# A change to a kernel

A Trainium2 kernel in raw Bass. Each change is traced through the code before it is run; then its result is given, and at the end why.

## The inputs

From the reference program:

~~~python
kernel_name = 'mk_xattn_ffn_d2_seqx_r4_d12f69'
~~~

The reference program's inputs, by name, type and shape:

~~~text
x: float32 [8, 256, 512]
ctx_2048: float32 [8, 256, 512]
L0_xattn_time_decay: float32 [512]
L0_xattn_time_first: float32 [512]
L0_ffn_sw1: float32 [256, 512]
L0_ffn_swg: float32 [256, 512]
L0_ffn_sw2: float32 [512, 256]
L0_ffn_rw1: float32 [16, 256, 128]
L0_ffn_rwg: float32 [16, 256, 128]
L0_ffn_rw2: float32 [16, 128, 256]
L0_ffn_Wg: float32 [16, 512]
L0_ffn_Wdown: float32 [128, 512]
L0_ffn_Wup: float32 [512, 128]
L0_ffn_biases: float32 [16]
L1_xattn_Wh: float32 [4, 128, 128]
L1_xattn_wg_w: float32 [512, 512]
L1_xattn_wo_w: float32 [512, 512]
L1_xattn_gn_gamma: float32 [512]
L1_xattn_gn_beta: float32 [512]
L1_ffn_Wsh_up: float32 [2, 512, 256]
L1_ffn_Wsh_down: float32 [2, 256, 512]
L1_ffn_Wrt_up: float32 [16, 512, 256]
L1_ffn_Wrt_down: float32 [16, 256, 512]
L1_ffn_W_router: float32 [512, 16]
~~~

## The kernel

This version passes the check below. Parts that the changes do not touch are left out, as marked.

~~~python
from contextlib import ExitStack
import concourse.bass as bass
from concourse import mybir
F32 = mybir.dt.float32
F32R = mybir.dt.float32r
BF16 = mybir.dt.bfloat16
I32 = mybir.dt.int32
U32 = mybir.dt.uint32
ALU = mybir.AluOpType
ACT = mybir.ActivationFunctionType
AX_X = mybir.AxisListType.X
P = 128
B, S, D = 8, 256, 512
T = B * S
NT = T // P
GT = 4
GW = GT * P
NG = NT // GT
KD = D // P
LAT, HID, E0 = 128, 256, 16
TOP0 = 8
SCALE0 = 2.5
HJ = HID // P
E1 = 16
SLOTS = 2 * NT + E1 - 1
LN_EPS = 1e-5
NEVER = -1e38
class Ticks:
    def __init__(self, sem, base=0):
        self.sem, self.base, self.n = sem, base, 0
    def tick(self, ins):
        ins.then_inc(self.sem, 1)
        self.n += 1
        return self.base + self.n
def product(pe, out, w, x, first=True, last=True):
    pe.matmul(out, w[0], x[0], start=first, stop=False)
    pe.matmul(out, w[0], x[1], start=False, stop=False)
    return pe.matmul(out, w[1], x[0], start=False, stop=last)
def whole(ap):
    return ap.bitcast(F32)
class Memory:
    def __init__(self, nc, ctx):
        self.nc, self.ctx, self.sems = nc, ctx, []
    def sb(self, name, shape, dtype=F32):
        return self.ctx.enter_context(self.nc.sbuf_tensor(name, shape, dtype))
    def pair(self, name, shape):
        return self.sb(name + "_hi", shape, F32R), self.sb(name + "_lo", shape, F32R)
    def bank(self, name, dtype=F32):
        return self.ctx.enter_context(self.nc.psum_tensor(name, [P, 512], dtype))
    def sem(self, name):
        self.sems.append(self.ctx.enter_context(self.nc.semaphore(name)))
        return self.sems[-1]
def wait_count(eng, sem, count):
    if not isinstance(count, int) or count > 0:
        eng.wait_ge(sem, count)
# ... lines 56 to 64 left out
def mix_stage(nc, kept, io):
    C_DOWN, C_SGATE, C_SUP, C_ROUTE = 0, LAT, LAT + HID, LAT + 2 * HID
    C_ALL = C_ROUTE + P
# ... lines 68 to 74 left out
        mem = Memory(nc, ctx)
        sb, sem = mem.sb, mem.sem
        front = mem.pair("w_front", [P, KD, C_ALL])
        raw = sb("w_raw", [P, 2, C_ROUTE + E0])
        shared_down = mem.pair("w_shared_down", [P, HJ, D])
        bias = sb("gate_bias", [P, E0])
# ... lines 81 to 89 left out
        minus_half = sb("minus_half", [P, GT])
        ctx_t = sb("ctx_t", [P, KD, GW])
        stats = sb("stats", [P, 2, GT, 6])
        meanvar = sb("meanvar", [P, 2, GT, 2])
        vareps = sb("vareps", [P, 2, GT])
        rstd = sb("rstd", [P, 2, GT])
        minus_mean = sb("minus_mean", [P, 2, GT])
        offset = sb("minus_mean_rstd", [P, 2, GT])
        xn = [sb(f"xn_{which}", [P, GT, D]) for which in range(2)]
# ... lines 99 to 107 left out
        logit_t = sb("logit_t", [E0, GW])
# ... lines 109 to 112 left out
        top8 = sb("top8", [P, NT, TOP0])
# ... lines 114 to 122 left out
        norm_bank = turn_bank + y_bank
# ... lines 124 to 126 left out
        set_dve, set_pool, set_act = sem("set_by_dve"), sem("set_by_pool"), sem("set_by_act")
        stats_ready, meanvar_ready, rstd_ready, vareps_ready, offset_ready, normed, turned = (
            [sem(f"{name}_{which}") for which in range(2)]
            for name in ("stats_ready", "meanvar_ready", "rstd_ready", "vareps_ready", "offset_ready", "normed", "turned"))
# ... lines 131 to 134 left out
        hi_ready, lo_ready = sem("xnt_hi_ready"), sem("xnt_lo_ready")
# ... lines 136 to 152 left out
        def flat(ap):
            return ap.rearrange("p c t -> p (c t)")
# ... lines 155 to 560 left out
    for sem in sems:
        pool.sem_clear(sem)
def latent_moe_stage(nc, kept, io):
    HALVES = NG * HJ
    C_UP, C_GATE, C_DOWN = 0, HID, 2 * HID
    C_ALL = 2 * HID + HJ * LAT
    SPLIT_LAG, DOWN_LAG = 2, 4
    with ExitStack() as ctx:
        mem = Memory(nc, ctx)
        sb, sem = mem.sb, mem.sem
        latp = mem.pair("latent_p", [P, T])
        raw = sb("expert_raw", [P, 2, C_ALL])
# ... lines 573 to 599 left out
        def _(sp):
# ... lines 601 to 609 left out
        def _(pool):
# ... lines 611 to 627 left out
        def _(act):
# ... lines 629 to 668 left out
        def _(dve):
# ... lines 670 to 706 left out
        def _(pe):
# ... lines 708 to 745 left out
class Split:
    def __init__(self, mem, name, parts, raw=None, loaded=None):
        self.parts = parts
        self.raw = raw if raw is not None else mem.sb(name + "_raw", [P, len(parts), max(p[3] for p in parts)])
        self.first_loaded, self.rest_loaded = loaded or (mem.sem(name + "_first_loaded"), mem.sem(name + "_rest_loaded"))
        self.hi_ready, self.lo_ready = mem.sem(name + "_hi_ready"), mem.sem(name + "_lo_ready")
    def raw_part(self, n):
        _, hi, _, width = self.parts[n]
        flat = self.raw[:, n, 0:width]
        return flat.rearrange("p (k e) -> p k e", k=hi.shape[1]) if len(hi.shape) == 3 else flat
    def load(self, eng):
        for n, (src, hi, _, width) in enumerate(self.parts):
            out = self.raw_part(n) if len(src.shape) == 3 and len(hi.shape) == 3 else self.raw[:, n, 0:width]
            eng.dma_start(out, src).then_inc(self.rest_loaded if n else self.first_loaded, 16)
    def on_scalar(self, act, parts):
        for n in parts:
            if n == 0:
                act.wait_ge(self.first_loaded, 16)
            if n == 1:
                act.wait_ge(self.rest_loaded, 16 * (len(self.parts) - 1))
            act.activation(self.parts[n][1], self.raw_part(n), ACT.Copy).then_inc(self.hi_ready, 1)
    def on_pool(self, pool, parts):
        for n in parts:
            _, hi, lo, _ = self.parts[n]
            pool.wait_ge(self.hi_ready, n + 1)
            pool.tensor_tensor(lo, self.raw_part(n), whole(hi), ALU.subtract).then_inc(self.lo_ready, 1)
    def on_vector(self, dve, parts):
        for n in parts:
            _, hi, lo, _ = self.parts[n]
            dve.wait_ge(self.hi_ready, n + 1)
            dve.tensor_tensor(lo, self.raw_part(n), whole(hi), ALU.subtract).then_inc(self.lo_ready, 1)
class Norm:
    def __init__(self, mem, name, eps, passed):
        self.eps, self.passed = eps, passed
        self.stats = mem.sb(name + "_stats", [P, GT, 6])
        self.meanvar = mem.sb(name + "_meanvar", [P, GT, 2])
        self.vareps = mem.sb(name + "_vareps", [P, GT])
        self.rstd = mem.sb(name + "_rstd", [P, GT])
        self.minus_half = mem.sb(name + "_minus_half", [P, GT])
        self.stats_ready, self.meanvar_ready = mem.sem(name + "_stats_ready"), mem.sem(name + "_meanvar_ready")
        self.half_set, self.vareps_ready = mem.sem(name + "_half_set"), mem.sem(name + "_vareps_ready")
        self.rstd_ready, self.normed = mem.sem(name + "_rstd_ready"), mem.sem(name + "_normed")
    def pool_start(self, pool):
        pool.memset(self.minus_half[:, :], -0.5).then_inc(self.half_set, 1)
        pool.wait_ge(self.half_set, 1)
    def on_pool(self, pool, n):
        wait_alone(pool, self.meanvar_ready, n * GT + GT, self.passed)
        pool.tensor_scalar(self.vareps[:, :], self.meanvar[:, :, 1], self.eps, None, ALU.add).then_inc(self.vareps_ready, 1)
        pool.wait_ge(self.vareps_ready, n + 1)
        wait_count(pool, self.normed, n * GT)
        pool.tensor_tensor(self.rstd[:, :], self.vareps[:, :], self.minus_half[:, :], ALU.pow).then_inc(self.rstd_ready, 1)
    def stats_on_vector(self, dve, n, i, row):
        dve.bn_stats(self.stats[:, i, :], row).then_inc(self.stats_ready, 1)
    def meanvar_on_vector(self, dve, n, meanwhile=None):
        for i in range(GT):
            wait_alone(dve, self.stats_ready, n * GT + i + 1, self.passed)
            dve.bn_aggr(self.meanvar[:, i, :], self.stats[:, i, :]).then_inc(self.meanvar_ready, 1)
        if meanwhile is not None:
            meanwhile()
        dve.wait_ge(self.rstd_ready, n + 1)
# ... lines 806 to 811 stand in the diff
        mem = Memory(nc, ctx)
        sb, sem = mem.sb, mem.sem
        w_up, w_head, w_gate = mem.pair("w_up0", [P, D]), mem.pair("w_head", [P, D]), mem.pair("w_ogate", [P, KD, D])
        split = Split(mem, "query_w",
# ... lines 816 to 818 left out
        norm = Norm(mem, "query_norm", LN_EPS, kept.passed)
        accp = mem.pair("accp", [P, GW])
        xn = sb("xn2", [P, GT, D])
# ... lines 822 to 826 left out
        row_filled, row_added = sem("row_filled"), sem("row_added")
        turned, hi_ready, lo_ready = sem("turned2"), sem("xn2t_hi"), sem("xn2t_lo")
# ... lines 829 to 833 left out
        def _(pool):
# ... lines 835 to 843 left out
        def _(sp):
# ... lines 845 to 849 left out
        def _(act):
# ... lines 851 to 877 left out
        def _(dve):
# ... lines 879 to 904 left out
        def _(pe):
# ... lines 906 to 945 left out
def attention_stage(nc, kept, io):
    H2 = S // 2
    MASKED = S + H2
    with ExitStack() as ctx:
        mem = Memory(nc, ctx)
        sb, sem = mem.sb, mem.sem
# ... lines 952 to 979 left out
        def _(sp):
# ... lines 981 to 985 left out
        def _(pool):
# ... lines 987 to 999 left out
        def _(act):
# ... lines 1001 to 1051 left out
        def _(dve):
# ... lines 1053 to 1111 left out
        def _(pe):
# ... lines 1113 to 1153 left out
def load_shared(eng, kept, io):
    first, rest = kept.shared_loaded
    eng.dma_start(kept.shared_raw[:, 0, 0:KD * E1].rearrange("p (k e) -> p k e", k=KD),
                  io["w_router"].rearrange("(k p) e -> p k e", p=P)).then_inc(first, 16)
    for k in range(KD):
        eng.dma_start(kept.shared_raw[:, 1 + k, :], io["wsh_up"][k * P:(k + 1) * P, :]).then_inc(rest, 16)
    for j in range(2 * HID // P):
        eng.dma_start(kept.shared_raw[:, 1 + KD + j, :], io["wsh_down"][j * P:(j + 1) * P, :]).then_inc(rest, 16)
def output_stage(nc, kept, io):
    GN_EPS = 1e-3
    with ExitStack() as ctx:
        mem = Memory(nc, ctx)
        sb, sem = mem.sb, mem.sem
# ... lines 1167 to 1172 stand in the diff
        z = sb("z", [P, 2, GW])
# ... lines 1174 to 1177 left out
        turned, y_read, z_ready, z_hi, z_lo = sem("turned4"), sem("y_read"), sem("z_ready"), sem("z_hi"), sem("z_lo")
        row_filled, row_added = sem("row4_filled"), sem("row4_added")
# ... lines 1180 to 1183 left out
        def _(pool):
            norm.pool_start(pool)
            norm.on_pool(pool, 0)
            split.on_pool(pool, range(len(split.parts)))
# ... lines 1188 to 1197 stand in the diff
            split.on_scalar(act, range(len(split.parts)))
            act.wait_ge(small_loaded, 16)
            def scaled(g, c):
                n = g * KD + c
                act.wait_ge(turned, n + 1)
                wait_count(act, z_ready, n - 1)
                act.activation(yt[:, c % 2], turn_bank[c][:, :], ACT.Identity, scale=gamma_beta[:, 0, c:c + 1],
                               bias=gamma_beta[:, 1, c:c + 1]).then_inc(y_read, 1)
            def hi_part(g, slot, c):
# ... lines 1207 to 1209 left out
                act.activation(zp[slot][0][:, c], z[:, c % 2], ACT.Copy).then_inc(z_hi, 1)
            def gated(g, slot):
# ... lines 1212 to 1214 left out
                    hi_part(g, slot, c - 1)
# ... lines 1216 to 1221 stand in the diff
                for i in range(GT):
                    norm.stats_on_vector(dve, g, i, out_row(g, i))
                norm.meanvar_on_vector(dve, g, meanwhile)
                wait_count(dve, turned, g * KD)
# ... lines 1226 to 1232 left out
            def lo_part(g, slot, c):
                dve.wait_ge(z_hi, g * KD + c + 1)
                dve.tensor_tensor(zp[slot][1][:, c], z[:, c % 2], whole(zp[slot][0][:, c]), ALU.subtract).then_inc(z_lo, 1)
            def norms_and_gated(g, slot):
                if g + 1 < NG:
                    norms(g + 1, meanwhile=lambda: gate(g, 0))
                else:
                    gate(g, 0)
                for c in range(1, KD):
# ... lines 1242 to 1258 stand in the diff
                for c in range(KD):
                    wait_count(pe, y_read, (g - 1) * KD + c + 1)
                    for i in range(GT):
                        if c == 0:
                            pe.wait_ge(norm.normed, g * GT + i + 1)
                        done = pe.transpose(turn_bank[c][:, i * P:(i + 1) * P], yn[:, i, c * P:(c + 1) * P], kept.ident[:, :])
                    done.then_inc(turned, 1)
            def rows(g):
                pe.wait_ge(split.lo_ready, KD)
                for i in range(GT):
                    wait_count(pe, row_added, g * GT - GT + i + 1)
                    for k in range(KD):
                        if i == 0:
                            pe.wait_ge(z_lo, g * KD + k + 1)
                        done = product(pe, row_bank[i][:, :], [x[:, k, i * P:(i + 1) * P] for x in zp[g % 2]],
                                       [w[:, k] for w in w_out], first=(k == 0), last=(k == KD - 1))
                    done.then_inc(row_filled, 1)
# ... lines 1276 to 1280 left out
def route_stage(nc, kept, io):
    NH = 2 * HID // P
    CU, CD = KD * HID, HJ * D
    RING, SETS, BEFORE, LAST = 4, 4, 2, NG - 1
    with ExitStack() as ctx:
        mem = Memory(nc, ctx)
# ... lines 1287 to 1293 stand in the diff
        top8, index8 = sb("top8_5", [P, NT, 8]), sb("index8", [P, NT, 8], U32)
        route_gate, route_row = sb("route_gate", [P, 2, NT]), sb("route_row", [P, 2, NT], I32)
        slot_token, slot_expert, slot_place = (sb(n, [P, SLOTS], I32) for n in ("slot_token", "slot_expert", "slot_place"))
        slot_limit = sb("slot_limit", [P, E1], I32)
        expert_no, slot_no, lane_no = sb("expert_no", [P, E1]), sb("slot_no", [P, SLOTS]), sb("lane_no", [P, P])
        tile_ends, tile_no, row_no = sb("tile_ends", [P, NT + 1]), sb("tile_no", [P, NT]), sb("row_no", [P, 1])
# ... lines 1300 to 1350 stand in the diff
        member_ready, counted, ids_hot, ids_filled = sem("member_ready"), sem("counted"), sem("ids_hot"), sem("ids_filled")
# ... lines 1352 to 1364 left out
        def flat(ap):
            return ap.rearrange("p a b -> p (a b)")
        def turned_x(part, g, cols):
            if g < BEFORE:
                return xnt_early[g][part][:, :, cols]
# ... lines 1370 to 1382 stand in the diff
                    sp.wait_ge(logit_filled, g + 1)
                    sp.wait_ge(up_filled, (g + 1) * NH)
                if e == RING:
                    sp.wait_ge(planned, 1)
                if e >= RING:
                    last = sp.value_load(slot_limit[0:1, e - RING:e - RING + 1], min_val=1, max_val=SLOTS)
                    sp.wait_ge(y_ready, last)
# ... lines 1390 to 1396 left out
                sp.dma_start(out[:, j, :], kept.x[:, j, :]).then_inc(out_stored, 16)
# ... lines 1398 to 1418 stand in the diff
                    (tile_no[:, :], [[1, NT]], 0, 0), (row_no[:, :], [[1, 1]], 0, 1)):
# ... lines 1420 to 1422 left out
            pool.memset(all_ones[:, :], 1.0).then_inc(set_pool, 1)
            pool.wait_ge(set_pool, 1)
            pool.memset(keep[:, :, 0:1], 0.0)
# ... lines 1426 to 1436 stand in the diff
                pool.indirect_dma_start(rows[:, s % 2, :], None, kept.xn_dram,
# ... lines 1438 to 1444 left out
            for stored in row_stored[0] + row_stored[1]:
                pool.wait_ge(stored, 16 * NG // 2)
# ... lines 1447 to 1449 left out
            pool.wait_ge(y_stored[0], 16 * ((SLOTS + 1) // 2))
            pool.wait_ge(y_stored[1], 16 * (SLOTS // 2))
            for j in range(NT):
                fetch_back(j)
# ... lines 1454 to 1479 stand in the diff
                wait_count(act, hid_lo, n - 1)
                act.activation(hid[:, j % 2], up_bank[j % 2][:, :], ACT.Gelu).then_inc(gelu_ready, 1)
                act.wait_ge(gelu_ready, n + 1)
                if j == 0:
                    wait_count(act, row_filled, g * GT)
                act.activation(hidp[0][:, j], hid[:, j % 2], ACT.Copy).then_inc(hid_hi, 1)
# ... lines 1486 to 1493 left out
            def up_weights(s, i):
# ... lines 1495 to 1498 left out
                act.activation(w_slot[i], w_ring[:, bass.ds(place, 1), 0:CU].rearrange("p o m -> p (o m)"), ACT.Copy
                               ).then_inc(w_copied, 1)
            def hidden_and_store(s, i, more=True):
                if more:
# ... lines 1503 to 1535 stand in the diff
            hidden_and_store(1, 1)
            with act.Fori(1, SLOTS // 2) as pair:
                s = 2 * pair
                hidden_and_store(s, 0)
# ... lines 1540 to 1556 stand in the diff
                    dve.tensor_tensor(turned_x(1, g, tile_cols(i)), by_chunk(norm_bank[i][:, :]),
                                      whole(turned_x(0, g, tile_cols(i))), ALU.subtract).then_inc(lo_ready, 1)
            def split_hidden(g, chunks):
                for j in chunks:
                    dve.wait_ge(hid_hi, g * NH + j + 1)
                    dve.tensor_tensor(hidp[1][:, j], hid[:, j % 2], whole(hidp[0][:, j]), ALU.subtract).then_inc(hid_lo, 1)
            def add_rows(g, tiles):
                for i in tiles:
                    row = kept.x[:, g * GT + i, :]
                    dve.wait_ge(row_filled, g * GT + i + 1)
                    dve.tensor_tensor(row, row, row_bank[i % 2][:, :], ALU.add).then_inc(row_added, 1)
            step = Ticks(plan)
            def on(ins):
                dve.wait_ge(plan, step.tick(ins))
            def along(ap, n, axis):
                shape = list(ap.shape)
# ... lines 1573 to 1579 stand in the diff
                    dve.wait_ge(plan, last - (g + 1) * GT + 1 + j)
                    found = step.tick(dve.max_index(index8[:, j], top8[:, j], logits[:, j]))
                return found
            def shift():
                peak = top8[:, :, 0]
                dve.tensor_tensor(route_gate[:, :, :], top8[:, :, 0:2].rearrange("p j c -> p c j"), along(peak, 2, 1),
                                  ALU.subtract).then_inc(shifted, 1)
                dve.tensor_tensor(logits[:, :, :], logits[:, :, :], along(peak, E1, 2), ALU.subtract).then_inc(shifted, 1)
            def weigh():
                dve.wait_ge(exped, 2)
                on(dve.tensor_reduce(total_exp[:, :], probs[:, :, :], AX_X, ALU.add))
                on(dve.reciprocal(total_exp[:, :], total_exp[:, :]))
                on(dve.tensor_tensor(route_gate[:, :, :], route_gate[:, :, :], along(total_exp[:, :], 2, 1), ALU.mult))
            def members(g, found):
                part = slice(g * GT, (g + 1) * GT)
                dve.wait_ge(plan, found)
                on(dve.tensor_copy(choice[:, :, part], index8[:, part, 0:2].rearrange("p j c -> p c j")))
                on(dve.tensor_tensor(picked[:, :, part], along(along(expert_no[:, :], GT, 1), 2, 1),
                                     along(choice[:, :, part], E1, 3), ALU.is_equal))
                dve.tensor_tensor(member[:, part], picked[:, 0, part], picked[:, 1, part], ALU.add).then_inc(member_ready, 1)
# ... lines 1600 to 1649 left out
            def result(s, i):
                dve.wait_ge(y_filled, s + 1)
                stored = (s - i) * 8
                wait_count(dve, y_stored[i], stored)
                dve.tensor_copy(y[:, i, :], row_bank[i][:, :]).then_inc(y_ready, 1)
            def combine(tiles):
                for j in tiles:
                    i, row = j % SETS, kept.x[:, j, :]
                    dve.wait_ge(row_added, j + 1)
                    dve.wait_ge(picks_fetched[i], (j // SETS) * 32 + 32)
                    dve.scalar_tensor_tensor(row, picks[:, i, 0, :], route_gate[:, 0, j:j + 1], row,
                                             ALU.mult, ALU.add).then_inc(half, 1)
# ... lines 1662 to 1679 stand in the diff
            split_hidden(0, (3,))
            place()
            add_rows(0, (0, 1))
            dve.wait_ge(split.lo_ready, len(split.parts))
            number_lanes()
            add_rows(0, (2,))
            for stored in row_stored[0]:
                dve.wait_ge(stored, 16 * NG // 2)
# ... lines 1688 to 1692 left out
            on(dve.scalar_tensor_tensor(slot_token[:, :], plan_bank[:, SLOTS:2 * SLOTS], float(P), id_part[:, :],
                                        ALU.mult, ALU.add))
            dve.sem_inc(planned, 1)
            split_hidden(1, range(NH))
            shift()
# ... lines 1698 to 1704 stand in the diff
            turned_rows(3, 1)
            result(1, 1)
            with dve.Fori(1, SLOTS // 2 - 1) as pair:
# ... lines 1708 to 1712 left out
            turned_rows(SLOTS - 1, 0)
# ... lines 1714 to 1719 stand in the diff
                combine((1 + i,))
# ... lines 1721 to 1729 left out
        @block.tensor
# ... lines 1731 to 1759 stand in the diff
                    n = g * NH + j
                    wait_count(pe, gelu_ready, n - 1)
                    for k in range(KD):
                        done = product(pe, up_bank[j % 2][:, :], [w[:, k, j * P:(j + 1) * P] for w in w_up],
                                       [turned_x(part, g, slice(0, GW))[:, k] for part in range(2)],
                                       first=(k == 0), last=(k == KD - 1))
                    done.then_inc(up_filled, 1)
            def down_part(g, tiles=range(GT)):
                pe.wait_ge(split.lo_ready, len(split.parts))
                for i in tiles:
                    wait_count(pe, row_added, g * GT + i - 1)
                    for j in range(NH):
                        if i == 0:
                            pe.wait_ge(hid_lo, g * NH + j + 1)
                        done = product(pe, row_bank[i % 2][:, :], [h[:, j, i * P:(i + 1) * P] for h in hidp],
                                       [w[:, j] for w in w_down], first=(j == 0), last=(j == NH - 1))
# ... lines 1776 to 1782 stand in the diff
                          ).then_inc(counted, 1)
# ... lines 1784 to 1819 left out
            def step(s, i, turn_next=True, behind=True):
# ... lines 1821 to 1824 left out
                    down(s - 1, 1 - i, place_of(s - 1))
# ... lines 1826 to 1849 stand in the diff
            down_part(1, (1,))
            step(0, 0, behind=False)
            step(1, 1)
# ... lines 1853 to 1868 left out
def build(nc, io):
    kept = Kept()
    with ExitStack() as ctx:
        mem = Memory(nc, ctx)
        kept.gate_dram = nc.dram_tensor("gate_scratch", [E0, T], F32).ap()
        kept.xn_dram = nc.dram_tensor("xn_scratch", [T, D], F32).ap()
        kept.y_dram = nc.dram_tensor("y_scratch", [SLOTS * P, D], F32).ap()
        kept.passed = mem.sem("passed")
        kept.x = mem.sb("x_rows", [P, NT, D])
        kept.ident = mem.sb("ident", [P, P])
        kept.ones = mem.sb("ones", [P, P])
        with ExitStack() as latent_ctx:
# ... lines 1881 to 1883 left out
            with ExitStack() as att_ctx:
                att = Memory(nc, att_ctx)
                kept.queries = att.sb("queries", [P, KD, T])
                kept.ogate = att.sb("ogate", [P, KD, T])
                kept.head_raw, kept.ctx_raw = att.sb("head_raw", [P, D]), att.sb("ctx_raw", [P, T])
                kept.head_loaded, kept.ctx_loaded = att.sem("head_loaded"), att.sem("first_ctx_loaded")
                query_stage(nc, kept, io)
# ... lines 1891 to 1905 stand in the diff
# ... lines 1906 to 1910 left out
    turned = table.transpose(2, 0, 1)
# ... lines 1912 to 1914 left out
    def rows(x):
        return np.ascontiguousarray(x)
# ... lines 1917 to 1945 left out
    arrays, io = {}, {}
    for name, a in layouts(inputs).items():
        arrays["in_" + name] = a
        io[name] = nc.dram_tensor("in_" + name, a.shape, mybir.dt.from_np(a.dtype), kind="ExternalInput").ap()
# ... lines 1950 to 1953 left out
~~~

## The check

Each version is built for the chip and then run in the instruction-level simulator with its race detector on. The run must end, and the outputs must be finite and agree with the reference within bounds. A version can fail by a data race, a semaphore race, a deadlock, NaN or inf, wrong values, a read of memory that it has not written, or a refusal by the build. The simulator fills memory that was never written with NaN and refuses most reads of bytes that still belong to an earlier tile.

## Change 1, to the kernel above

~~~diff
--- before.py
+++ after.py
@@ -806,6 +806,42 @@
     def rows_on_vector(self, dve, i, row, out):
         dve.tensor_scalar(out, row, self.meanvar[:, i, 0:1], self.rstd[:, i:i + 1],
                           ALU.subtract, ALU.mult).then_inc(self.normed, 1)
+class RouterNorm:
+    def __init__(self, mem):
+        self.stats, self.meanvar = mem.sb("route_stats", [P, NT, 6]), mem.sb("route_meanvar", [P, NT, 2])
+        self.vareps, self.minus_mean, self.minus_half, self.rstd, self.offset = (mem.sb("route_" + n, [P, NT]) for n in (
+            "vareps", "minus_mean", "minus_half", "rstd", "offset"))
+        self.rows = mem.sb("route_rows_even", [P, GT, D])
+        self.stats_ready, self.meanvar_ready = mem.sem("route_stats_ready"), mem.sem("route_meanvar_ready")
+        self.half_set, self.vareps_ready = mem.sem("route_half_set"), mem.sem("route_vareps_ready")
+        self.rstd_ready, self.offset_ready = mem.sem("route_rstd_ready"), mem.sem("route_offset_ready")
+        self.normed = [mem.sem(f"route_normed{g}") for g in range(NG)]
+        self.row_stored = [[mem.sem(f"row5_stored{b}_{i}") for i in range(GT)] for b in range(2)]
+    def stats_on_vector(self, dve, x, tiles):
+        for n in tiles:
+            dve.bn_stats(self.stats[:, n, :], x[:, n, :]).then_inc(self.stats_ready, 1)
+    def means_on_vector(self, dve, g):
+        for n in range(g * GT, (g + 1) * GT):
+            dve.wait_ge(self.stats_ready, n + 1)
+            dve.bn_aggr(self.meanvar[:, n, :], self.stats[:, n, :]).then_inc(self.meanvar_ready, 1)
+    def pool_start(self, pool):
+        pool.memset(self.minus_half[:, :], -0.5).then_inc(self.half_set, 1)
+        pool.wait_ge(self.half_set, 1)
+    def factors_on_pool(self, pool, g):
+        part = slice(g * GT, (g + 1) * GT)
+        pool.wait_ge(self.meanvar_ready, g * GT + GT)
+        pool.tensor_scalar(self.vareps[:, part], self.meanvar[:, part, 1], LN_EPS, None, ALU.add).then_inc(self.vareps_ready, 1)
+        pool.tensor_scalar(self.minus_mean[:, part], self.meanvar[:, part, 0], -1.0, None, ALU.mult).then_inc(self.vareps_ready, 1)
+        pool.wait_ge(self.vareps_ready, 2 * g + 2)
+        pool.tensor_tensor(self.rstd[:, part], self.vareps[:, part], self.minus_half[:, part], ALU.pow).then_inc(self.rstd_ready, 1)
+        pool.wait_ge(self.rstd_ready, g + 1)
+        pool.tensor_tensor(self.offset[:, part], self.minus_mean[:, part], self.rstd[:, part], ALU.mult).then_inc(self.offset_ready, 1)
+    def row_on_scalar(self, act, x, n, out):
+        act.activation(out, x[:, n, :], ACT.Identity, scale=self.rstd[:, n:n + 1], bias=self.offset[:, n:n + 1]
+                       ).then_inc(self.normed[n // GT], 1)
+    def row_on_vector(self, dve, x, n, out):
+        dve.tensor_scalar(out, x[:, n, :], self.meanvar[:, n, 0:1], self.rstd[:, n:n + 1],
+                          ALU.subtract, ALU.mult).then_inc(self.normed[n // GT], 1)
 def query_stage(nc, kept, io):
     FILLS = 2 * KD
     with ExitStack() as ctx:
@@ -1167,6 +1203,7 @@
         w_out = mem.pair("w_out", [P, KD, D])
         split = Split(mem, "out_w", [(io["wo"][k * P:(k + 1) * P, :], w_out[0][:, k], w_out[1][:, k], D) for k in range(KD)])
         norm = Norm(mem, "out_norm", GN_EPS, kept.passed)
+        shared, router = kept.shared_split, kept.router_norm
         gamma_beta = sb("gamma_beta", [P, 2, KD])
         yn = sb("yn", [P, GT, D])
         yt = sb("yt", [P, 2, GW])
@@ -1188,10 +1225,19 @@
             norm.on_pool(pool, 1)
             with pool.Fori(2, NG) as g:
                 norm.on_pool(pool, g)
+            router.pool_start(pool)
+            router.factors_on_pool(pool, 0)
+            shared.on_pool(pool, range(3))
+            router.factors_on_pool(pool, 1)
+            shared.on_pool(pool, range(3, 1 + KD))
+            router.factors_on_pool(pool, 2)
         @block.sync
         def _(sp):
             split.load(sp)
             load_shared(sp, kept, io)
+            for i in range(GT):
+                sp.wait_ge(router.normed[0], i + 1)
+                sp.dma_start(kept.xn_dram[i * P:(i + 1) * P, :], router.rows[:, i, :]).then_inc(router.row_stored[0][i], 16)
         @block.scalar
         def _(act):
             act.dma_start(gamma_beta[:, :, :], io["gamma_beta"]).then_inc(small_loaded, 16)
@@ -1216,6 +1262,11 @@
                 hi_part(g, slot, KD - 1)
             for g in range(NG):
                 gated(g, g % 2)
+            act.wait_ge(norm.normed, NT)
+            shared.on_scalar(act, range(len(shared.parts)))
+            act.wait_ge(router.offset_ready, 1)
+            for i in range(GT):
+                router.row_on_scalar(act, kept.x, i, router.rows[:, i, :])
         @block.vector
         def _(dve):
             def norms(g, meanwhile=None):
@@ -1242,17 +1293,35 @@
                     gate(g, c)
                     lo_part(g, slot, c - 1)
                 lo_part(g, slot, KD - 1)
-            def rows(g):
-                for i in range(GT):
+            def rows(g, tiles=range(GT)):
+                for i in tiles:
                     row = kept.x[:, g * GT + i, :]
                     dve.wait_ge(row_filled, g * GT + i + 1)
                     dve.tensor_tensor(row, row, row_bank[i][:, :], ALU.add).then_inc(row_added, 1)
+            def router_stats(first, last):
+                dve.wait_ge(row_added, last + 1)
+                router.stats_on_vector(dve, kept.x, range(first, last + 1))
             norms(0)
             norms_and_gated(0, 0)
-            for g in range(1, NG):
+            for g in range(1, NG - 1):
                 norms_and_gated(g, g % 2)
                 rows(g - 1)
-            rows(NG - 1)
+            norms_and_gated(NG - 1, 1)
+            rows(NG - 2, range(3))
+            router_stats(0, 3)
+            router.means_on_vector(dve, 0)
+            rows(NG - 2, (3,))
+            router_stats(4, 6)
+            rows(NG - 1, (0,))
+            router_stats(7, 8)
+            router.means_on_vector(dve, 1)
+            rows(NG - 1, (1,))
+            router_stats(9, 11)
+            router.means_on_vector(dve, 2)
+            rows(NG - 1, (2,))
+            router_stats(12, 13)
+            rows(NG - 1, (3,))
+            dve.wait_ge(row_added, NT)
         @block.tensor
         def _(pe):
             def turns(g):
@@ -1287,7 +1356,6 @@
         sb, sem = mem.sb, mem.sem
         w_up, w_down, w_route, xnt_late, hid = kept.w_shup, kept.w_shdown, kept.w_route, kept.xnt_late, kept.hid
         hidp = mem.pair("hid5p", [P, NH, GW])
-        logit_t = sb("logit5_t", [E1, GW])
         logits = sb("logits5", [P, NT, E1])
         probs = sb("probs5", [P, NT, E1])
         total_exp = sb("total_exp", [P, NT])
@@ -1300,51 +1368,37 @@
         keep = sb("keep", [P, E1, NT])
         before_me, all_ones = sb("before_me", [P, P], BF16), sb("all_ones", [P, P], BF16)
         choice = sb("choice", [P, 2, NT])
-        picked = sb("picked", [P, 2, NT, E1])
+        picked, wide = kept.picked, kept.wide
         member = sb("member", [P, NT, E1], BF16)
         counts = sb("counts", [P, E1, NT])
         base = sb("base", [P, NT, E1])
-        wide = sb("wide", [P, SLOTS, E1])
         tiles, slot_end, slot_start = sb("tiles5", [P, E1]), sb("slot_end", [P, E1]), sb("slot_start", [P, E1])
         slot_of, slot_high = sb("slot_of", [P, SLOTS]), sb("slot_high", [P, SLOTS])
         rank, first, skip, lane = (sb(n, [P, 2, NT]) for n in ("rank", "first_slot", "skip_slots", "lane"))
         id_part = sb("id_part", [P, SLOTS])
-        stats, meanvar = sb("route_stats", [P, NT, 6]), sb("route_meanvar", [P, NT, 2])
-        vareps, minus_mean, minus_half, rstd, offset = (sb("route_" + n, [P, NT]) for n in (
-            "vareps", "minus_mean", "minus_half", "rstd", "offset"))
-        split = Split(mem, "shared_w",
-                      [(io["w_router"].rearrange("(k p) e -> p k e", p=P), w_route[0][:, :, 0:E1],
-                        w_route[1][:, :, 0:E1], KD * E1)]
-                      + [(io["wsh_up"][k * P:(k + 1) * P, :], w_up[0][:, k], w_up[1][:, k], D) for k in range(KD)]
-                      + [(io["wsh_down"][j * P:(j + 1) * P, :], w_down[0][:, j], w_down[1][:, j], D) for j in range(NH)],
-                      raw=kept.shared_raw, loaded=kept.shared_loaded)
+        split, router = kept.shared_split, kept.router_norm
+        row_stored = router.row_stored
         with ExitStack() as early_ctx:
             early = Memory(nc, early_ctx)
             xnt_early = [early.pair(f"xn3t_early{g}", [P, KD, GW]) for g in range(BEFORE)]
-            xn = early.sb("xn3", [P, 2, GT, D])
+            xn = [router.rows, early.sb("xn3_odd", [P, GT, D])]
         w_ring = sb("w_ring", [P, RING, CU + CD])
-        rows = sb("slot_rows", [P, 2, D])
         xt = [sb(f"slot_xt{i}", [P, KD, P]) for i in range(2)]
         mid_t = [sb(f"slot_mid_t{i}", [P, HJ, P]) for i in range(2)]
-        y = sb("slot_y", [P, 2, D])
+        rows, y = router.rows[:, 0:2], router.rows[:, 2:4]
         w_slot = [hid[:, :, :].rearrange("p n t -> p (n t)"), sb("slot_w_up", [P, CU])[:, :]]
         picks = kept.picks
         lane_hot = split.raw[:, 0:4, :].rearrange("p n m -> p (n m)").bitcast(BF16).rearrange("p (c j l) -> p c j l", c=2, j=NT)
-        slot_ids = xn[:, 0].rearrange("p n d -> p (n d)")[:, 0:2 * NT * SLOTS].bitcast(BF16).rearrange(
+        slot_ids = xn[0][:, :, :].rearrange("p n d -> p (n d)")[:, 0:2 * NT * SLOTS].bitcast(BF16).rearrange(
             "p (c j h s) -> p c j h s", c=2, j=NT, h=2)
         turn_bank = [mem.bank(f"turn5{i}") for i in range(2)]
         logit_bank, plan_bank = mem.bank("logit5"), mem.bank("plan5")
         up_bank = [mem.bank(f"up5{i}") for i in range(2)]
         row_bank = [mem.bank(f"row5{i}") for i in range(2)]
         norm_bank = turn_bank + row_bank
-        set_pool, pad_set = sem("set5_pool"), sem("pad5_set")
-        stats_ready, meanvar_ready, half_set = sem("route_stats_ready"), sem("route_meanvar_ready"), sem("route_half_set")
-        vareps_ready, rstd_ready, offset_ready = sem("route_vareps_ready"), sem("route_rstd_ready"), sem("route_offset_ready")
-        normed = sem("route_normed")
-        row_stored = [[sem(f"row5_stored{b}_{i}") for i in range(GT)] for b in range(2)]
+        set_pool = sem("set5_pool")
         turned, hi_ready, lo_ready = sem("turned5"), sem("xn3t_hi"), sem("xn3t_lo")
         logit_filled, logit_read = sem("logit_filled"), sem("logit_read")
-        logit_turned, logits_ready = sem("logit_turned"), sem("logits_ready")
         up_filled, gelu_ready, hid_hi, hid_lo = sem("up5_filled"), sem("gelu_ready"), sem("hid5_hi"), sem("hid5_lo")
         row_filled, row_added = sem("row5_filled"), sem("row5_added")
         shifted, exped, plan = sem("shifted"), sem("exped"), sem("plan_steps")
@@ -1370,13 +1424,15 @@
             return xnt_late[part][:, :, slice((g - BEFORE) * GW + cols.start, (g - BEFORE) * GW + cols.stop)]
         def tile_cols(i):
             return slice(i * P, (i + 1) * P)
+        def filled_logits(g):
+            return (logit_bank, plan_bank)[g % 2][:, 0:GT * E1].rearrange("p (i e) -> p i e", i=GT)
         @block.sync
         def _(sp):
             out_rows = kept.xn_dram.rearrange("(n p) d -> p n d", p=P)
-            for g in range(NG):
-                for i in range(GT):
-                    sp.wait_ge(normed, g * GT + i + 1)
-                    sp.dma_start(out_rows[:, g * GT + i, :], xn[:, g % 2, i, :]).then_inc(row_stored[g % 2][i], 16)
+            for g in range(1, NG):
+                for i in range(GT):
+                    sp.wait_ge(router.normed[g], i + 1)
+                    sp.dma_start(out_rows[:, g * GT + i, :], xn[g % 2][:, i, :]).then_inc(row_stored[g % 2][i], 16)
             for e in range(E1):
                 if e < RING and e % (RING // BEFORE) == 0:
                     g = e // (RING // BEFORE)
@@ -1398,21 +1454,6 @@
             sp.wait_ge(out_stored, 16 * NT)
         @block.gpsimd
         def _(pool):
-            def norm_factors(g):
-                part = slice(g * GT, (g + 1) * GT)
-                pool.wait_ge(meanvar_ready, g * GT + GT)
-                pool.tensor_scalar(vareps[:, part], meanvar[:, part, 1], LN_EPS, None, ALU.add).then_inc(vareps_ready, 1)
-                pool.tensor_scalar(minus_mean[:, part], meanvar[:, part, 0], -1.0, None, ALU.mult).then_inc(vareps_ready, 1)
-                pool.wait_ge(vareps_ready, 2 * g + 2)
-                pool.tensor_tensor(rstd[:, part], vareps[:, part], minus_half[:, part], ALU.pow).then_inc(rstd_ready, 1)
-                pool.wait_ge(rstd_ready, g + 1)
-                pool.tensor_tensor(offset[:, part], minus_mean[:, part], rstd[:, part], ALU.mult).then_inc(offset_ready, 1)
-            pool.memset(minus_half[:, :], -0.5).then_inc(half_set, 1)
-            for part in w_route:
-                pool.memset(part[:, :, E1:P].bitcast(F32), 0.0).then_inc(pad_set, 1)
-            pool.wait_ge(half_set, 1)
-            norm_factors(0)
-            split.on_pool(pool, range(1))
             for tile, pattern, base_value, per_partition in (
                     (expert_no[:, :], [[1, E1]], 0, 0), (slot_no[:, :], [[1, SLOTS]], 0, 0),
                     (lane_no[:, :], [[1, P]], 0, 0), (tile_ends[:, :], [[P, NT + 1]], 0, 0),
@@ -1426,11 +1467,7 @@
             pool.memset(tile_ends[:, 0:1], -1.0)
             pool.affine_select(out=before_me[:, :], in_=kept.ones[:, :], pattern=[[1, P]], compare_op=ALU.is_gt,
                                fill=0.0, base=0, channel_multiplier=-1).then_inc(set_pool, 1)
-            norm_factors(1)
-            split.on_pool(pool, range(1, 3))
-            norm_factors(2)
-            split.on_pool(pool, range(3, 1 + KD))
-            norm_factors(3)
+            router.factors_on_pool(pool, NG - 1)
             split.on_pool(pool, range(1 + KD, len(split.parts)))
             def fetch(s):
                 wait_count(pool, row_turned, s - 1)
@@ -1454,26 +1491,15 @@
         @block.scalar
         def _(act):
             def normed_x(g):
-                act.wait_ge(offset_ready, g + 1)
-                for i in range(GT):
-                    n = g * GT + i
-                    if g >= 2:
-                        act.wait_ge(turned, n - 2 * GT + 1)
-                        act.wait_ge(row_stored[g % 2][i], 16)
-                    act.activation(xn[:, g % 2, i, :], kept.x[:, n, :], ACT.Identity, scale=rstd[:, n:n + 1],
-                                   bias=offset[:, n:n + 1]).then_inc(normed, 1)
+                act.wait_ge(router.offset_ready, g + 1)
+                for i in range(GT):
+                    act.wait_ge(turned, (g - 2) * GT + i + 1)
+                    act.wait_ge(row_stored[g % 2][i], 16)
+                    router.row_on_scalar(act, kept.x, g * GT + i, xn[g % 2][:, i, :])
             def high_x(g):
                 for i in range(GT):
                     act.wait_ge(turned, g * GT + i + 1)
                     act.activation(turned_x(0, g, tile_cols(i)), by_chunk(norm_bank[i][:, :]), ACT.Copy).then_inc(hi_ready, 1)
-            def logits_copy(g):
-                act.wait_ge(logit_filled, g + 1)
-                wait_count(act, logit_turned, g)
-                act.activation(logit_t[:, :], logit_bank[0:E1, :], ACT.Copy).then_inc(logit_read, 1)
-            def turned_logits(g):
-                act.wait_ge(logit_turned, g + 1)
-                act.activation(flat(logits[:, g * GT:(g + 1) * GT, :]), plan_bank[:, g * GT * E1:(g + 1) * GT * E1], ACT.Copy
-                               ).then_inc(logits_ready, 1)
             def gelu(g, j):
                 n = g * NH + j
                 act.wait_ge(up_filled, n + 1)
@@ -1503,33 +1529,19 @@
                     up_weights(s + 1, 1 - i)
                 hidden(s, i)
                 store(s - 1, 1 - i)
-            split.on_scalar(act, range(len(split.parts)))
-            normed_x(0)
-            normed_x(1)
             high_x(0)
             normed_x(2)
             high_x(1)
             normed_x(3)
-            logits_copy(0)
             high_x(2)
-            turned_logits(0)
-            logits_copy(1)
             high_x(3)
-            turned_logits(1)
-            logits_copy(2)
-            turned_logits(2)
-            gelu(0, 0)
-            logits_copy(3)
-            turned_logits(3)
-            for j in range(1, NH):
-                gelu(0, j)
-            for j in range(NH):
-                gelu(1, j)
-            act.wait_ge(shifted, 2)
-            act.activation(flat(probs[:, :, :]), flat(logits[:, :, :]), ACT.Exp).then_inc(exped, 1)
-            act.activation(flat(route_gate[:, :, :]), flat(route_gate[:, :, :]), ACT.Exp).then_inc(exped, 1)
+            for g in range(BEFORE):
+                for j in range(NH):
+                    gelu(g, j)
             act.wait_ge(planned, 1)
             act.wait_ge(hid_lo, BEFORE * NH)
+            for stored in row_stored[1]:
+                act.wait_ge(stored, 16 * NG // 2)
             up_weights(0, 0)
             up_weights(1, 1)
             hidden(0, 0)
@@ -1540,17 +1552,18 @@
                 hidden_and_store(s + 1, 1)
             hidden_and_store(SLOTS - 1, 0, more=False)
             store(SLOTS - 1, 0)
+            act.wait_ge(shifted, 2)
+            act.activation(flat(probs[:, :, :]), flat(logits[:, :, :]), ACT.Exp).then_inc(exped, 1)
+            act.activation(flat(route_gate[:, :, :]), flat(route_gate[:, :, :]), ACT.Exp).then_inc(exped, 1)
             for g in range(BEFORE, NG):
                 for j in range(NH):
                     gelu(g, j)
         @block.vector
         def _(dve):
-            def x_stats(g):
-                for n in range(g * GT, (g + 1) * GT):
-                    dve.bn_stats(stats[:, n, :], kept.x[:, n, :]).then_inc(stats_ready, 1)
-                for n in range(g * GT, (g + 1) * GT):
-                    dve.wait_ge(stats_ready, n + 1)
-                    dve.bn_aggr(meanvar[:, n, :], stats[:, n, :]).then_inc(meanvar_ready, 1)
+            def normed_x(g):
+                dve.wait_ge(router.rstd_ready, g + 1)
+                for i in range(GT):
+                    router.row_on_vector(dve, kept.x, g * GT + i, xn[g % 2][:, i, :])
             def low_x(g):
                 for i in range(GT):
                     dve.wait_ge(hi_ready, g * GT + i + 1)
@@ -1573,7 +1586,9 @@
                 shape.insert(axis, n)
                 return ap.unsqueeze(axis).to_broadcast(shape)
             def best(g):
-                dve.wait_ge(logits_ready, g + 1)
+                dve.wait_ge(logit_filled, g + 1)
+                dve.tensor_copy(logits[:, g * GT:(g + 1) * GT, :], filled_logits(g)).then_inc(logit_read, 1)
+                dve.wait_ge(logit_read, g + 1)
                 for j in range(g * GT, (g + 1) * GT):
                     last = step.tick(dve.max(top8[:, j], logits[:, j]))
                 for j in range(g * GT, (g + 1) * GT):
@@ -1662,18 +1677,19 @@
                     dve.wait_ge(half, j + 1)
                     dve.scalar_tensor_tensor(row, picks[:, i, 1, :], route_gate[:, 1, j:j + 1], row,
                                              ALU.mult, ALU.add).then_inc(added, 1)
-            for g in range(NG):
-                x_stats(g)
+            router.stats_on_vector(dve, kept.x, range(NT - 2, NT))
+            router.means_on_vector(dve, NG - 1)
+            normed_x(1)
             low_x(0)
             low_x(1)
+            dve.wait_ge(set_pool, 2)
+            members(0, best(0))
             low_x(2)
-            members(0, best(0))
+            members(1, best(1))
             low_x(3)
-            members(1, best(1))
             members(2, best(2))
-            split_hidden(0, (0,))
             members(3, best(3))
-            split_hidden(0, (1,))
+            split_hidden(0, (0, 1))
             plan_rows()
             split_hidden(0, (2,))
             plan_tiles()
@@ -1698,7 +1714,6 @@
             add_rows(1, (0,))
             turned_rows(0, 0)
             add_rows(1, (1,))
-            weigh()
             turned_rows(1, 1)
             turned_rows(2, 0)
             result(0, 0)
@@ -1714,6 +1729,7 @@
             for s in range(SLOTS - 3, SLOTS):
                 result(s, s % 2)
             add_rows(1, (2, 3))
+            weigh()
             combine((0,))
             for i in range(GT):
                 split_hidden(2, (i,))
@@ -1731,29 +1747,20 @@
         def _(pe):
             def x_turns(g):
                 for i in range(GT):
-                    pe.wait_ge(normed, g * GT + i + 1)
+                    pe.wait_ge(router.normed[g], i + 1)
                     wait_count(pe, lo_ready, (g - 1) * GT + i + 1)
                     for c in range(KD):
-                        done = pe.transpose(norm_bank[i][:, c * P:(c + 1) * P], xn[:, g % 2, i, c * P:(c + 1) * P],
+                        done = pe.transpose(norm_bank[i][:, c * P:(c + 1) * P], xn[g % 2][:, i, c * P:(c + 1) * P],
                                             kept.ident[:, :])
                     done.then_inc(turned, 1)
             def logits_part(g):
-                pe.wait_ge(lo_ready, g * GT + GT)
-                pe.wait_ge(split.lo_ready, 1)
-                pe.wait_ge(pad_set, 2)
-                wait_count(pe, logit_read, g)
-                for k in range(KD):
-                    done = product(pe, logit_bank[:, :], [w[:, k] for w in w_route],
-                                   [turned_x(part, g, slice(0, GW))[:, k] for part in range(2)],
-                                   first=(k == 0), last=(k == KD - 1))
+                wait_count(pe, logit_read, g - 1)
+                for i in range(GT):
+                    pe.wait_ge(lo_ready, g * GT + i + 1)
+                    for k in range(KD):
+                        done = product(pe, filled_logits(g)[:, i], [turned_x(part, g, tile_cols(i))[:, k] for part in range(2)],
+                                       [w[:, k] for w in w_route], first=(k == 0), last=(k == KD - 1))
                 done.then_inc(logit_filled, 1)
-            def turn_logits(g):
-                pe.wait_ge(logit_read, g + 1)
-                for i in range(GT):
-                    n = g * GT + i
-                    done = pe.transpose(plan_bank[:, n * E1:(n + 1) * E1], logit_t[:, i * P:(i + 1) * P],
-                                        kept.ident[0:E1, 0:E1])
-                done.then_inc(logit_turned, 1)
             def up_part(g, chunks=range(NH)):
                 pe.wait_ge(split.lo_ready, 1 + KD)
                 for j in chunks:
@@ -1776,7 +1783,6 @@
                     done.then_inc(row_filled, 1)
             def count_members():
                 pe.wait_ge(member_ready, NG)
-                pe.wait_ge(logits_ready, NG)
                 pe.wait_ge(set_pool, 2)
                 pe.matmul(plan_bank[:, 0:NT * E1], before_me[:, :], flat(member[:, :, :]), start=True, stop=True)
                 pe.matmul(plan_bank[:, NT * E1:2 * NT * E1], all_ones[:, :], flat(member[:, :, :]), start=True, stop=True
@@ -1826,24 +1832,18 @@
             x_turns(0)
             x_turns(1)
             logits_part(0)
+            x_turns(2)
+            logits_part(1)
+            x_turns(3)
+            logits_part(2)
+            logits_part(3)
             up_part(0, (0,))
-            x_turns(2)
-            turn_logits(0)
-            logits_part(1)
-            up_part(0, (1,))
-            x_turns(3)
-            turn_logits(1)
-            logits_part(2)
-            turn_logits(2)
-            logits_part(3)
-            turn_logits(3)
-            up_part(0, (2,))
             count_members()
-            up_part(0, (3,))
+            up_part(0, (1, 2, 3))
             down_part(0)
-            up_part(1, (0, 1, 2))
+            up_part(1, (0,))
             sum_ids()
-            up_part(1, (3,))
+            up_part(1, (1, 2, 3))
             down_part(1, (0,))
             pe.wait_ge(planned, 1)
             turn(0, 0)
@@ -1891,15 +1891,26 @@
                 attention_stage(nc, kept, io)
         with ExitStack() as route_ctx:
             route = Memory(nc, route_ctx)
+            kept.w_route = route.pair("w_route", [P, KD, E1])
             kept.w_shup, kept.w_shdown = route.pair("w_shup", [P, KD, D]), route.pair("w_shdown", [P, KD, D])
             kept.xnt_late = route.pair("xn3t_late", [P, KD, T // 2])
             kept.hid = route.sb("hid5", [P, 2, GW])
-            kept.w_route = route.pair("w_route", [P, KD, P])
+            kept.wide = route.sb("wide", [P, SLOTS, E1])
+            kept.picked = route.sb("picked", [P, 2, NT, E1])
             with ExitStack() as raw_ctx:
                 kept.shared_raw = Memory(nc, raw_ctx).sb("shared_w_raw", [P, 1 + 2 * KD, D])
             kept.picks = route.sb("picks", [P, 4, 2, D])
             kept.shared_rest = route.sb("shared_w_rest", [P, D])
             kept.shared_loaded = route.sem("shared_w_first_loaded"), route.sem("shared_w_rest_loaded")
+            kept.shared_split = Split(
+                route, "shared_w",
+                [(io["w_router"].rearrange("(k p) e -> p k e", p=P), kept.w_route[0][:, :, :], kept.w_route[1][:, :, :],
+                  KD * E1)]
+                + [(io["wsh_up"][k * P:(k + 1) * P, :], kept.w_shup[0][:, k], kept.w_shup[1][:, k], D) for k in range(KD)]
+                + [(io["wsh_down"][j * P:(j + 1) * P, :], kept.w_shdown[0][:, j], kept.w_shdown[1][:, j], D)
+                   for j in range(2 * HID // P)],
+                raw=kept.shared_raw, loaded=kept.shared_loaded)
+            kept.router_norm = RouterNorm(route)
             output_stage(nc, kept, io)
             route_stage(nc, kept, io)
 def decay_mask():
~~~

### Trace

1. Hunks in order.
 - New `RouterNorm`: SBUF statistics, `rows` [P,4,512], its own semaphores, `normed` per group, `row_stored` per parity and tile.
 - `output_stage`: Pool gains factors 0–2 and shared lo parts 0–4. SP stores group 0. ACT gains all shared hi parts and rows 0–3. DVE gains statistics for tiles 0–13.
 - `route_stage`: `logit_t`, `pad_set`, `logit_turned` and `logits_ready` go. `xn[0]` becomes `router.rows`; `rows` and `y` become its halves.
 - Logits are made token-major, alternating `logit_bank` and `plan_bank`, and copied by DVE. `normed_x(1)` moves to DVE. Exp and `weigh` move late, and PE is reordered.
 - `build`: `w_route` becomes [P,KD,16] and comes first; `wide` and `picked` precede the raw weights; the split and the router live in `route`.

2. Statistics in the output stage. After the loop, `rows(0)` and `rows(1)` give `row_added` 8, and `rows(NG - 2, range(3))` gives 11. `router_stats(0, 3)` waits 4. Then 12 against a wait of 7, 13 against 9, 14 against 12, 15 against 14. Each wait covers the row being read, and each is reachable. Means 0, 1 and 2 need statistics up to tiles 3, 7 and 11, which are issued first. Tiles 14–15 and mean 3 run in the route stage. Every `bn_aggr` waits `stats_ready` n+1.

3. Does the output stage hang? Pool `factors_on_pool(0)` needs `meanvar_ready` 4, from DVE, which waits on no router work. `shared.on_pool(range(3))` needs `hi_ready` 3 from ACT after `act.wait_ge(norm.normed, NT)`; 16 normalised rows meet that. Part 1 waits `16 * (len(self.parts) - 1)` = 128, and `load_shared` issues 4+4 such DMAs. ACT then needs `offset_ready` 1, which Pool gives before it waits for any shared part. No cycle.

4. ACT now writes `w_shup` and `w_shdown` during the output stage. Could those bytes still hold attention results? The source of `out_row` is not printed. If it lies in freed attention memory, `norm.normed` 16 follows every row read. The gate products are finished too, since ACT has run every `gated` and its last `hi_part` before this point. Pool's lo writes wait on ACT's hi.

5. Space in the output stage, bytes per partition. Kept: 32768+512+512 = 33792. Route: `w_route` 512, shared weights 32768, `xnt_late` 32768, `hid` 4096, `wide` 3008, `picked` 2048, raw 18432 (`picks` 16384 and `shared_rest` 2048 reuse exactly that), router 8192+384+128+320 = 9024; sum 102656. Stage: `w_out` 16384, raw 8192, `yn` 8192, `yt` 4096, `z` 4096, norm 176, `gamma_beta` 32, and `zp`, if it is two pairs of [P,KD,GW], 32768; sum 73936. Total 210384 against about 208 KiB, the usable figure in the Trainium skill's SBUF page. It fits by about 2,400, with the unseen declaration of `zp` as the assumption. In the route stage `logit_t` goes and the late overlay shrinks.

6. The logits matmul: stationary is a [128,128] slice of `turned_x`, moving is `w_route[:, k]` [128,16], output [128,16] in one bank. Both are F32R pairs, matching `product`. Does start on tile i+1 damage tile i in the same bank? The Trainium skill's PSUM page says the first matmul clears bits, not data, and tile i's group has finished. Columns 0–63 survive.

7. Bank reuse. g=2 waits `logit_read` 1 and g=3 waits 2, so each waits for the copy out of its own bank. `count_members` overwrites `plan_bank` after `member_ready` 4; DVE reaches that only after `best(3)` waits `logit_read` 4. The removed `logits_ready` wait is covered.

8. Removed waits in `logits_part`: `split.lo_ready, 1` and `pad_set`. There is no padding now. Part 0 of the router weights is split in the previous stage, on ACT and Pool. PE relies on the stage boundary, whose code is left out; the old kernel likewise had DVE read `kept.x` in route with no wait after output's adds. `expert_no` reaches DVE through the new `dve.wait_ge(set_pool, 2)`: `all_ones` and `affine_select` give the two increments, after the iota instructions on Pool.

9. Front of the route stage, checked for a cycle. PE: turns 0, turns 1, logits 0, turns 2, logits 1, turns 3, logits 2, logits 3. Turns 2 needs `lo_ready` 8 and `normed[2]`; ACT gives that after `turned` 1–4 and `row_stored[0][i]` 16. DVE does `low_x(0)` and `low_x(1)`, then `best(0)` needs `logit_filled` 1, before PE's turns 2. Turns 3 needs `lo_ready` 12, from `low_x(2)`, which follows `best(0)` only. Logits 3 needs `low_x(3)` and `logit_read` 2. All advance.

10. Middle. PE needs `member_ready` 4 before up chunk 1; DVE produces it before `split_hidden(0, (0, 1))`, which needs chunks 0 and 1. Chunk n=4 needs `gelu_ready` 3. `sum_ids` now precedes chunks 5–7, a smaller demand ahead of `planned`. Late Exp: ACT needs `shifted` 2, made right after `planned`; `weigh` needs `exped` 2, and DVE has issued every `result` by then. ACT's later `gelu(2, 0)` needs `row_filled` 8, which the adds before `weigh` allow. No cycle shows in printed lines.

11. Overlays. `w_ring` is 32768 bytes, exactly the two early pairs, guarded by `logit_filled` and `up_filled`. `xt`, `mid_t` and most of `slot_w_up` now cover `xn3_odd` (8192). ACT's first `slot_w_up` write covers part of `xn3_odd`; the added loop over `row_stored[1]` waiting 32 orders it after the stores of group 3. DVE's `xt` follows a fetched row, and Pool waits for all `row_stored` at 32 (fetch order partly left out).

12. `slot_ids` takes 1504 of 2048 words in `router.rows`, so it overlaps `rows` and `y[0]`. Slot fetches need `slot_token`, and `result` follows `planned`; `planned` follows the read of `plan_bank`, so PE has finished reading `slot_ids`. `row_stored[0]` at 32 precedes its write.

13. Semaphores: each `normed[g]` has a single incrementing engine (DVE only for 1), and `row_stored` is one per slot, with the second store ordered behind a wait for the first.

14. No fault follows from the printed lines. The riskiest access looks to be ACT's `slot_w_up` write over `xn3_odd`, ordered by `act.wait_ge(stored, 16 * NG // 2)`. Remaining doubt lies with the stage boundary, the tight space and omitted lines. The version is expected to pass.

Verdict before the run: it passes the check (chance of passing: 77 in 100).

### Result

The version passed the check. It also gave the right result on a Trainium2 chip.

## Why change 1 passed

A near version failed with a data race:

~~~text
RaceCondition: Single-core race (core 0)
READ(ogate) without proper synchronization with prior op WRITE(shared_w_raw) that updates shared_w_first_loaded to 16, but this READ only waited on shared_w_first_loaded >= 0. The prior op is SDMA packets on HWDGE queue of SP (qSPDynamicHW) engines 0,1,2,3,4,5,6,7,8,9,10,11,12,13,14,15 (#57 on engine 0).
Prior Instruction I-5135 :  SP DMACopy out=[dt.float32@shared_w_raw_set:[[4608, 128], [16, 4], [1, 16]]] in=[dt.float32@in_w_router_set:[[16, 128], [2048, 4], [1, 16]]] queue=qSPDynamicHW mode=Copy oob_is_err=True cce_op=AluOpType.bypass single_packet=False ant_dge_precooked=True  update:S[shared_w_first_loaded]+=16
[cut]
~~~

From that version to this one (the hunks that bear on the fault; 7 others are left out):

~~~diff
--- before.py
+++ after.py
@@ -1369,9 +1369,8 @@
         before_me, all_ones = sb("before_me", [P, P], BF16), sb("all_ones", [P, P], BF16)
         choice = sb("choice", [P, 2, NT])
-        picked = sb("picked", [P, 2, NT, E1])
+        picked, wide = kept.picked, kept.wide
         member = sb("member", [P, NT, E1], BF16)
         counts = sb("counts", [P, E1, NT])
         base = sb("base", [P, NT, E1])
-        wide = sb("wide", [P, SLOTS, E1])
         tiles, slot_end, slot_start = sb("tiles5", [P, E1]), sb("slot_end", [P, E1]), sb("slot_start", [P, E1])
         slot_of, slot_high = sb("slot_of", [P, SLOTS]), sb("slot_high", [P, SLOTS])
@@ -1893,4 +1896,6 @@
             kept.xnt_late = route.pair("xn3t_late", [P, KD, T // 2])
             kept.hid = route.sb("hid5", [P, 2, GW])
+            kept.wide = route.sb("wide", [P, SLOTS, E1])
+            kept.picked = route.sb("picked", [P, 2, NT, E1])
             with ExitStack() as raw_ctx:
                 kept.shared_raw = Memory(nc, raw_ctx).sb("shared_w_raw", [P, 1 + 2 * KD, D])
~~~

The fragile place is where `shared_w_raw` lands. `load_shared` starts right after `split.load(sp)` in the output stage and waits for nothing, so its bytes must not be ones that the stage still reads.

In the passing kernel before, the buffers ahead of it took 32768 (shared weights) + 32768 (`xnt_late`) + 4096 (`hid`) + 4096 (`w_route` at width P) = 73728 bytes per partition. Here `w_route` is E1 wide and takes 512. Without more, the raw buffer would start at 70144, 3584 bytes lower. The near version did that, with `wide` and `picked` still allocated inside `route_stage`. Its message names the write of the router weights into `shared_w_raw`, and a read of `ogate` that waited only for `shared_w_first_loaded >= 0`.

The lines `kept.wide = route.sb("wide", [P, SLOTS, E1])` and `kept.picked = ...` add 3008 + 2048 bytes ahead of it, so it starts at 75200, above the old 73728. Those spacers are first written in the route stage.

The reader is likely the output stage's `gate`; its body and the allocations before `att_ctx` are left out. The rule comes from the message: a write into bytes another instruction still reads needs proper synchronization, here an ordering wait. Here disjoint placement replaces that wait.

The trace in hindsight. The forecast was right, but its reasons missed the main risk. Step 4 asked about old attention bytes only for ACT's writes to `w_shup` and `w_shdown`, never for the unwaited raw DMA; step 5 summed sizes without comparing start offsets. Step 14 then named another access as the riskiest.

Two details are false. Step 11: "most of `slot_w_up`": `xt` and `mid_t` take 6144 of 8192 bytes, so 2048 of its 4096 overlap, half. Step 10: `shifted` "made right after `planned`": `split_hidden(1, range(NH))` stands between.

Steps 4, 5, 8 and 11 leaned on left-out lines (the `out_row` source, `zp`, the stage boundary, the fetch order). The pass settles that the build found space and that the simulator found no race there.

To carry over. When a buffer allocated early in a stack is shrunk, recompute the start of each later buffer that an early DMA fills without a wait, and compare it with the start in the passing kernel.
